# A change to a kernel

A Trainium2 kernel in raw Bass. Each change is traced through the code before it is run; then its result is given, and at the end why.

## The inputs

From the reference program:

~~~python
kernel_name = 'mk_perceiver_d1_seqx_r4_75b70d'
~~~

The reference program's inputs, by name, type and shape:

~~~text
x: float32 [2, 256, 512]
ctx_2048: float32 [2, 4096, 512]
mask_BxSx4224_bf0: bool [2, 256, 1056]
L0_xattn_wq: float32 [512, 512]
L0_xattn_wk: float32 [512, 512]
L0_xattn_wv: float32 [512, 512]
L0_xattn_wo: float32 [512, 512]
L0_attn_wq: float32 [512, 512]
L0_attn_wk: float32 [512, 512]
L0_attn_wv: float32 [512, 512]
L0_attn_wo: float32 [512, 512]
L0_attn_fq1_w: float32 [32, 32]
L0_attn_fq1_b: float32 [32]
L0_attn_fq2_w: float32 [32, 32]
L0_attn_fq2_b: float32 [32]
L0_attn_fk1_w: float32 [32, 32]
L0_attn_fk1_b: float32 [32]
L0_attn_fk2_w: float32 [32, 32]
L0_attn_fk2_b: float32 [32]
L0_attn_norm_w: float32 [32]
L0_ffn_w_gate: float32 [2048, 512]
L0_ffn_w_up: float32 [2048, 512]
L0_ffn_w_down: float32 [512, 2048]
~~~

## The kernel

This version passes the check below. Parts that the changes do not touch are left out, as marked.

~~~python
import concourse.bass as bass
from concourse import mybir
from contextlib import ExitStack
import numpy as np
B, L, D = 2, 256, 512
KV = 4096
HEADS, DK = 16, 32
FF = 2048
P = 128
QT = L // P
T4 = B * QT
DC = D // P
CH = 512
# ... lines 14 to 23 left out
ROUND = 12582912.0
# ... lines 25 to 27 left out
def perceiver_layer(nc, x, ctx, consts, xwq, xwk, xwv, xwo, awq, awk, awv, awo,
# ... lines 29 to 44 left out
    with es:
# ... lines 46 to 57 left out
        vn = slot(VN_SLOT)
# ... lines 59 to 68 left out
        probs = sb("probs", [P, QT, CH], fp32)
# ... lines 70 to 72 left out
        ident = cst[:, 0:P]
# ... lines 74 to 86 left out
        mbias = sb("mbias", [P, QT], fp32)
# ... lines 88 to 97 left out
        rndc = sb("rndc", [P, 1], fp32)
# ... lines 99 to 104 left out
        qsc = sb("qsc", [P, T4], fp32)
# ... lines 106 to 109 left out
        ps = es.enter_context(nc.psum_tensor("ps", [P, 8, 512], fp32))
        half = [ps[:, 0:4, :], ps[:, 4:8, :]]
        S = ps[:, 4:6, :]
        PV = ps[:, 6:8, :]
        TPb = ps[:, 0:2, :].rearrange("p a (k q) -> p (a k) q", q=256)
# ... lines 115 to 129 left out
        h_ready = sem("h_ready")
        full = sem("full")
        hi_done = sem("hi_done")
        lo_done = sem("lo_done")
# ... lines 134 to 145 left out
        bias_ready = sem("bias_ready")
        diff_ready = sem("diff_ready")
        probs_ready = sem("probs_ready")
# ... lines 149 to 151 left out
        kT_lo = sem("kT_lo")
# ... lines 153 to 156 left out
        pT_lo = sem("pT_lo")
# ... lines 158 to 161 left out
        a_norm = sem("a_norm")
# ... lines 163 to 197 left out
        q_rec = sem("q_rec")
        q_sc = sem("q_sc")
        q_rnd = sem("q_rnd")
# ... lines 201 to 223 left out
        h_sb = acc
        T, PA, PB, PX, U = "transpose", "product, transposed", "product", "product into x", "unit"
        R1 = [(T, XSRC[0], None, w0),
              (T, h_sb, None, hT),
# ... lines 228 to 231 left out
              (PB, hT, w0, vn),
              (T, XSRC[3], None, w1)]
        R2 = [(T, XSRC[0], None, qT),
# ... lines 235 to 240 left out
              (T, h_sb, None, hT),
              (PB, hT, w0, vn),
# ... lines 243 to 246 left out
        Q1T, K1T, V1 = w0, w1, vn
# ... lines 248 to 254 left out
        ort = wst[0:HEADS, 1, 0:B * L].rearrange("p (b n) -> p b n", b=B)
        orr = wst[0:HEADS, 1, B * L:2 * B * L].rearrange("p (b n) -> p b n", b=B)
        onorm = wst[:, 2, :].rearrange("p (e n) -> p e n", e=4)
        def o_part(b, h, v):
            if b == 0:
                return (knT, hT)[h][v][:, 3, :].rearrange("p (e n) -> p e n", e=2)
            return qT[v][:, 2 * h:2 * h + 2, 0:L]
        ROUNDS = R1 + R2 + R3
        N1, N2 = len(R1), len(R1) + len(R2)
        def fulls_before(n):
            return sum(1 if r[0] == U else 4 for r in ROUNDS[:n])
        def splits_before(n):
            return sum(4 for r in ROUNDS[:n] if r[0] in (T, PA, PB))
        def xupds_before(n):
            return sum(4 for r in ROUNDS[:n] if r[0] == PX)
        def banks_free(pe, n, m):
            if n >= 2:
                kind, unit = ROUNDS[n - 2][:2]
                if kind == U:
                    pe.wait_ge(ffn_ev, unit + 1)
                elif kind == PX:
                    pe.wait_ge(x_upd, xupds_before(n - 2) + m + 1)
                else:
# ... lines 278 to 293 stand in the diff
                banks_free(pe, n, 3)
                for blk in range(16):
                    last = nc.tensor.transpose(bank16(4 * (n % 2))[:, blk * P:(blk + 1) * P],
                                               tern[:, a % 2, blk * P:(blk + 1) * P], identb[:, :])
                last.then_inc(full, 1)
            elif kind == T and tile_ready is not None:
                done, before = tile_ready
                for t in range(T4):
                    pe.wait_ge(done, before + t + 1)
                    for c in range(DC):
                        if t == 0:
                            banks_free(pe, n, c)
                        last = nc.tensor.transpose(dst[:, c, t * P:(t + 1) * P], a[:, t, c * P:(c + 1) * P], ident)
                        if t == T4 - 1:
                            last.then_inc(full, 1)
            elif kind == T:
                for c in range(DC):
                    banks_free(pe, n, c)
                    for t in range(4):
                        last = nc.tensor.transpose(dst[:, c, t * P:(t + 1) * P], a[:, t, c * P:(c + 1) * P],
# ... lines 314 to 320 stand in the diff
                return
            if kind == U:
                act.wait_ge(full, fulls_before(n) + 1)
                nc.scalar.activation(wt8[:, a, :], bank16(4 * (n % 2)), ACT.Copy, saturate=False).then_inc(ffn_ev, 1)
                return
            for m in banks:
                act.wait_ge(full, fulls_before(n) + m + 1)
                nc.scalar.copy(dst[0][:, m, :], half[n % 2][:, m, :]).then_inc(hi_done, 1)
        def round_dve(dve, n, banks=range(4)):
            kind, _, _, dst = ROUNDS[n]
            if kind in (U, PX):
                return
            for m in banks:
                dve.wait_ge(hi_done, splits_before(n) + m + 1)
                nc.vector.tensor_tensor(dst[1][:, m, :], half[n % 2][:, m, :], raw(dst[0][:, m, :]), ALU.subtract)\
                    .then_inc(lo_done, 1)
# ... lines 337 to 340 left out
        def tile_stats(dve, which, t, n=None):
            if which == 0:
                dve.wait_ge(x_loaded[t], 16)
            else:
                dve.wait_ge(full, fulls_before(n) + t + 1)
                nc.vector.tensor_tensor(x_sb[:, t, :], x_sb[:, t, :], half[n % 2][:, t, :], ALU.add).then_inc(x_upd, 1)
# ... lines 347 to 351 left out
            nc.vector.tensor_scalar(vare[:, t:t + 1], mv[:, t, 1:2], LN_EPS, None, ALU.add).then_inc(ln_ve, 1)
        def tile_norm(dve, which, t):
            dve.wait_ge(ln_rs, T4 * which + t + 1)
            nc.vector.tensor_scalar(h_sb[:, t, :], x_sb[:, t, :], mv[:, t, 0:1], rstd[:, t:t + 1],
                                    ALU.subtract, ALU.mult).then_inc(h_ready, 1)
        def layer_norm(dve, which, n=None):
# ... lines 358 to 370 left out
        silu = probs
# ... lines 372 to 385 left out
        def butterfly(eng, t, s, lo, hi, done):
# ... lines 387 to 393 left out
            api.tensor_tensor(dst[:, :, 0, :, :], src[:, :, 0, :, :], src[:, :, 1, :, :], ALU.add).then_inc(done, 1)
            api.tensor_tensor(dst[:, :, 1, :, :], src[:, :, 0, :, :], src[:, :, 1, :, :], ALU.subtract).then_inc(done, 1)
        @block.sync
        def _(sp):
            sp.dma_start(ident, consts[:, 0:P]).then_inc(ident_loaded, 16)
# ... lines 399 to 435 left out
        def _(pool):
# ... lines 437 to 441 left out
            for f, (w, bias) in enumerate(((fq1_w, fq1_b), (fq2_w, fq2_b), (fk1_w, fk1_b), (fk2_w, fk2_b))):
                for m in range(4):
                    pool.dma_start(fwn[32 * m:32 * m + 32, f, 32 * m:32 * m + 32], w).then_inc(small_loaded, 16)
                    pool.dma_start(fb[32 * m:32 * m + 32, f:f + 1], bias.rearrange("(p a) -> p a", a=1))\
# ... lines 446 to 448 left out
            def value_low(k, par):
                pool.wait_ge(v_hi, k + 1)
                nc.gpsimd.tensor_tensor(vbuf[par][1], stage[:, par, :, :], raw(vbuf[par][0]), ALU.subtract)\
# ... lines 452 to 456 left out
            pool.wait_ge(full, fulls_before(N2 - 1))
# ... lines 458 to 460 left out
            def maps_split(u):
                pool.wait_ge(qm_hi, u + 1)
                for m in range(4):
                    rows = slice(32 * m, 32 * m + 32)
                    place = slice(u % 2 * L, (u % 2 + 1) * L)
# ... lines 466 to 470 left out
            for u in range(7):
                if u < 6:
                    maps_split(u + 2)
                b, e = u // 4, u % 4
                pool.wait_ge(o_copied, u + 1)
                nc.gpsimd.tensor_tensor(osq[:, e, b * L:(b + 1) * L], acc[:, e, b * L:(b + 1) * L],
                                        acc[:, e, b * L:(b + 1) * L], ALU.mult).then_inc(o_sq, 1)
            inverse_root(pool, 2)
            for t in range(T4):
                pool.wait_ge(x_done, 4 * t + 4)
                for s in range(4):
                    butterfly(pool, t, s, VCOLS, P, bfly_p)
        @block.tensor
        def _(pe):
            pe.wait_ge(ident_loaded, 16)
# ... lines 486 to 494 stand in the diff
                    pe.wait_ge(probs_ready, g)
                for q in range(QT):
                    for c in range(DC):
                        for j, (u, v) in enumerate(PASS):
                            last = nc.tensor.matmul(S[:, q, 0:n], qT[u][:, c, b * L + q * P:b * L + (q + 1) * P],
                                                    keys[v][:, c, :], start=(c == 0 and j == 0),
                                                    stop=(c == DC - 1 and j == 2))
                last.then_inc(scores, 1)
            def transpose_keys(k, par, load):
                pe.wait_ge(ctx_loaded[par], load)
                for c in range(DC):
                    for t in range(KT):
                        last = nc.tensor.transpose(half[0][:, c, t * P:(t + 1) * P],
                                                   stage[:, par, t, c * P:(c + 1) * P], ident)
                last.then_inc(kT_full, 1)
            def weigh(vals, kts, t0):
                for q in range(QT):
                    for t in range(kts):
                        for j, (u, v) in enumerate(PASS):
# ... lines 514 to 533 stand in the diff
                    last = nc.tensor.transpose(bank16(2)[:, blk * P:(blk + 1) * P], tern[:, par, blk * P:(blk + 1) * P],
                                               identb[:, :])
                last.then_inc(ffn_T, 1)
            def totals(n):
                pe.wait_ge(pool_init, 3)
                pe.wait_ge(ffn_abs, 4 * (n + 1))
                nc.tensor.matmul(ps[:, 4, 0:UNITS], ones[:, :], asum[:, :], start=True, stop=True).then_inc(ffn_tot, 1)
            def step(b, k, par, last_chunk=False, load=None, unit=None, after_unit=None, total=None, after_total=None):
                g = k + B
                pe.wait_ge(kT_lo, k + 1)
                if after_total is not None:
                    pe.wait_ge(ffn_sum, after_total + 1)
                score(b, g, kT, CH)
                pe.wait_ge(pT_lo, g)
                pe.wait_ge(acc_done, g - 1)
                if after_unit is not None:
                    pe.wait_ge(ffn_ev, after_unit + 1)
                if not last_chunk:
                    transpose_keys(k + 1, 1 - par, load)
                pe.wait_ge(v_lo, k)
                weigh(vbuf[1 - par], KT, 0)
                if not last_chunk:
                    pe.wait_ge(kT_lo, k + 2)
                transpose_probs(g, KT)
                if total is not None:
# ... lines 559 to 567 stand in the diff
            pe.wait_ge(acc_done, 1)
            transpose_keys(1, 1, 16)
            weigh(vn, 2, 2)
            pe.wait_ge(kT_lo, 2)
            transpose_probs(2, KT)
            step(0, 1, 1, load=32, total=0)
            pe.wait_ge(ffn_sum, 1)
            with pe.Fori(0, 2) as i:
                for s in range(2):
                    step(0, 2 * i + (2 + s), s, load=16 * i + (32, 48)[s], unit=2 * i + s, after_unit=2 * i + (s - 1))
            step(0, 6, 0, load=64, after_unit=3)
            step(0, 7, 1, load=80, total=1)
            step(1, 8, 0, load=80, after_total=1)
            with pe.Fori(0, 2) as i:
                for s in range(2):
                    step(1, 2 * i + (9 + s), 1 - s, load=16 * i + 96, unit=2 * i + (4 + s), after_unit=2 * i + (3 + s))
            step(1, 13, 1, load=128, total=2, after_unit=7)
            step(1, 14, 0, load=128, unit=8, after_total=2)
            step(1, 15, 1, last_chunk=True, unit=9)
            pe.wait_ge(pT_lo, NSTEP)
            pe.wait_ge(acc_done, NSTEP - 1)
            pe.wait_ge(v_lo, B * CPB)
            weigh(vbuf[1], KT, 0)
            pe.wait_ge(ffn_ev, 10)
            for n in range(N1, N2):
                kind, r = ROUNDS[n][0], n - N1
                if r in (0, 2, 4):
# ... lines 595 to 607 stand in the diff
                        last = nc.tensor.transpose(ps[:, 2, f * P:(f + 1) * P], fwn[:, f, :], ident)
                    last.then_inc(fw_full, 1)
            def feature_map(u, s):
                b, e = u // 4, u % 4
                src, ready, done = ((Q1T, q_prod, fq_full), (K1T, k_prod, fk_full))[s]
# ... lines 613 to 619 stand in the diff
                                                src[q][:, e, b * L:(b + 1) * L], start=(j == 0), stop=(j == 2))
                last.then_inc(done, 1)
            def feature_maps(u):
                for s in range(2):
                    feature_map(u, s)
            def lin_scores(u):
                b, e = u // 4, u % 4
                pe.wait_ge(k_lo, u + 1)
                pe.wait_ge(qm_lo, 4 * u + 4)
                if u:
                    pe.wait_ge(ls_mask, u)
                    pe.wait_ge(ls_lo, 2 * u - 1)
                for n, (kt, qt) in enumerate(BLOCKS):
                    for j, (p, q) in enumerate(PASS):
                        last = nc.tensor.matmul(ps[:, n, :], K2T[p][:, e, b * L + kt * P:b * L + (kt + 1) * P],
                                                Qm[q][:, :, u % 2 * L + qt * P:u % 2 * L + (qt + 1) * P],
# ... lines 636 to 649 left out
            def sum_squares(u):
# ... lines 651 to 657 left out
                nc.tensor.matmul(ps[0:HEADS, 3, 0:L], gather[:, DC * (3 - e):DC * (3 - e) + HEADS],
                                 osq[:, e, b * L:(b + 1) * L], start=(e == 0), stop=(e == 3)).then_inc(ss_full, 1)
            def spread_root(b, h, bank):
                pe.wait_ge(o_rec, b + 1)
                for e in (2 * h, 2 * h + 1):
                    last = nc.tensor.matmul(ps[:, bank, e % 2 * L:(e % 2 + 1) * L], spread[:, e * P:(e + 1) * P], orr[:, b, :],
                                            start=True, stop=True)
                last.then_inc(bc_full, 1)
            def transpose_out_weight(h):
                for c in (2 * h, 2 * h + 1):
                    if h:
                        pe.wait_ge(lo_done, splits_before(N2) + c - 1)
                    for t in range(4):
                        last = nc.tensor.transpose(ps[:, 6 + c % 2, t * P:(t + 1) * P], XSRC[3][:, t, c * P:(c + 1) * P], ident)
# ... lines 672 to 681 left out
            round_banks(pe, N2 - 1, range(0, 2))
            feature_map(0, 0)
            round_banks(pe, N2 - 1, range(2, 4))
# ... lines 685 to 712 left out
            split(pe, N2)
# ... lines 714 to 734 left out
            def transpose_sums(t):
                pe.wait_ge(bfly_v, 8 * t + 8)
                pe.wait_ge(bfly_p, 8 * t + 8)
                for j in range(4):
                    pe.wait_ge(x_done, min(4 * T4, 4 * t + 7 + j // 2))
                    for i in range(4 * j, 4 * j + 4):
                        last = nc.tensor.transpose(ps[:, j, i % 4 * P:(i % 4 + 1) * P], X[t % 2][:, i * P:(i + 1) * P], ident)
# ... lines 742 to 799 left out
        def _(act):
            for n in range(N1):
                round_act(act, n)
            def magnitudes(j, place, loaded, spare=0):
                act.wait_ge(w_loaded[place], loaded)
                nc.scalar.activation(tern[:, spare, :], wst[:, place, :], ACT.Abs, accum_out=asum[:, bass.ds(j, 1)])\
                    .then_inc(ffn_abs, 1)
            def unit_out(j):
                act.wait_ge(ffn_T, j + 1)
                nc.scalar.activation(wt8[:, bass.ds(j, 1), :], bank16(2).unsqueeze(1), ACT.Copy, saturate=False)\
                    .then_inc(ffn_ev, 1)
            def value_high(k, par, load, waited):
                act.wait_ge(ctx_loaded[par], load)
                if k == 0:
                    act.wait_ge(scores, B)
# ... lines 815 to 824 stand in the diff
                nc.scalar.activation(alpha[:, par, :], mdiff[:, par, :], ACT.Exp, scale=XSCALE).then_inc(alpha_ready, 1)
            def keys_high(k):
                act.wait_ge(kT_full, k + 1)
                for s in range(2):
                    nc.scalar.copy(kT[0][:, 2 * s:2 * s + 2, :], half[0][:, 2 * s:2 * s + 2, :]).then_inc(kT_hi, 1)
            def probs_high(g, kts):
                act.wait_ge(pT_full, g + 1)
                nc.scalar.copy(pT[0][:, 0:kts, :], TPb[:, 0:kts, :]).then_inc(pT_hi, 1)
            act.wait_ge(inits, 1)
            for j in range(3):
                if j == 2:
# ... lines 836 to 844 stand in the diff
                g = k + B
                value_high(k, par, load, waited)
                softmax(g, par, CH)
                if more:
                    keys_high(k + 1)
                probs_high(g, KT)
                if unit is not None:
                    unit_out(unit)
                if mags is not None:
                    magnitudes(*mags, spare=par)
            softmax(2, 0, CH)
            keys_high(1)
            probs_high(2, KT)
            act.wait_ge(ffn_abs, 2)
# ... lines 859 to 873 left out
            for n in range(N1, N2 - 1):
# ... lines 875 to 878 left out
            def map_bias(u, s):
                src, dst, bias, scale, given, used, done = (
# ... lines 881 to 884 left out
                nc.scalar.activation(dst[:, u % 2, :], ps[:, src, 0:L], ACT.Identity, bias=bias, scale=scale).then_inc(done, 1)
            def queries_high(u):
# ... lines 887 to 889 left out
                for m in range(4):
                    rows = slice(32 * m, 32 * m + 32)
                    last = nc.scalar.copy(Qm[0][rows, m, u % 2 * L:(u % 2 + 1) * L], prodQ[rows, u % 2, :])
                last.then_inc(qm_hi, 1)
            def keys_high_of(u):
                b, e = u // 4, u % 4
                act.wait_ge(k_prod, u + 1)
                nc.scalar.copy(K2T[0][:, e, b * L:(b + 1) * L], prodK[:, u % 2, :]).then_inc(k_hi, 1)
# ... lines 898 to 904 left out
            def out_copy(u):
                b, e = u // 4, u % 4
                act.wait_ge(lo_full, u + 1)
                for m in range(4):
                    rows = slice(32 * m, 32 * m + 32)
                    last = nc.scalar.copy(acc[rows, e, b * L:(b + 1) * L].rearrange("p (a n) -> p a n", a=2),
                                          ps[rows, 4:6, m * P:(m + 1) * P])
                last.then_inc(o_copied, 1)
            def root(b):
                act.wait_ge(ss_full, 4 * b + 4)
                nc.scalar.activation(ort[:, b, :], ps[0:HEADS, 3, 0:L], ACT.Sqrt, scale=1.0 / DK, bias=epsc[0:HEADS, 0:1])\
                    .then_inc(o_root, 1)
            def out_high(b, h):
                act.wait_ge(o_norm, 2 * b + h + 1)
                nc.scalar.copy(o_part(b, h, 0), onorm[:, 2 * h:2 * h + 2, b * L:(b + 1) * L]).then_inc(o_hi, 1)
# ... lines 920 to 922 left out
            round_act(act, N2 - 1, range(0, 2))
# ... lines 924 to 926 left out
            round_act(act, N2 - 1, range(2, 4))
# ... lines 928 to 934 left out
            for u in range(8):
# ... lines 936 to 940 left out
                if u >= 6:
                    for c in (2 * u - 12, 2 * u - 11):
                        act.wait_ge(full, fulls_before(N2) + c + 1)
# ... lines 944 to 951 left out
                if u == 7:
                    act.wait_ge(o_copied, 8)
                    nc.scalar.activation(osq[:, 3, L:2 * L], acc[:, 3, L:2 * L], ACT.Square).then_inc(o_sq_last, 1)
# ... lines 955 to 960 left out
            def gate_silu(t, q):
                act.wait_ge(g_full, 4 * t + q + 1)
                if 4 * t + q >= 2:
                    act.wait_ge(x_done, 4 * t + q - 1)
                nc.scalar.activation(silu[:, q % 2, :], ps[:, q % 2 * 2, :], ACT.Silu, scale=gsc[:, t:t + 1]).then_inc(g_act, 1)
            def transform_in(t):
                for j in range(4):
                    act.wait_ge(xt_full, 4 * t + j + 1)
                    if j == 0 and t:
                        act.wait_ge(y_full, 2 * t)
                    nc.scalar.copy(XT[:, 4 * j:4 * j + 4, :].rearrange("p i n -> p (i n)"), ps[:, j, :]).then_inc(xt_done, 1)
            def scale_round(t, h):
                act.wait_ge(z_amax, 6 * t + 6)
                if t:
                    act.wait_ge(z_ready, 2 * t)
                cols = slice(h * FF // 2, (h + 1) * FF // 2)
                nc.scalar.activation(zr[:, cols], Z[:, cols], ACT.Identity, scale=zmax[:, 2, t:t + 1], bias=rndc[:, 0:1])\
                    .then_inc(z_rnd, 1)
            def z_out(t, h):
                act.wait_ge(zT_full, 2 * t + h + 1)
# ... lines 981 to 993 stand in the diff
                else:
                    transform_in(t)
                if t:
                    scale_round(t - 1, 0)
                    scale_round(t - 1, 1)
                if t + 1 < T4:
                    gate_silu(t + 1, 1)
                    gate_silu(t + 1, 2)
                if t:
                    z_out(t - 1, 0)
                    z_out(t - 1, 1)
                if t + 1 < T4:
                    gate_silu(t + 1, 3)
                    transform_in(t)
# ... lines 1008 to 1012 left out
        def _(dve):
# ... lines 1014 to 1016 left out
            nc.vector.tensor_copy(identb[:, :], ident).then_inc(inits, 1)
            nc.vector.memset(nmax[:, :, :, :], -LOWEST).then_inc(inits, 1)
            nc.vector.memset(lsum[:, :, :], 0.0).then_inc(inits, 1)
            for n in range(N1):
                round_dve(dve, n)
            nc.vector.memset(epsc[:, :], RMS_EPS).then_inc(inits, 1)
            nc.vector.memset(rndc[:, :], ROUND).then_inc(inits, 1)
# ... lines 1024 to 1026 left out
            def thresholds(n):
                dve.wait_ge(ffn_tot, n + 1)
                nc.vector.tensor_reduce(wtot[:, :], ps[:, 4, 0:UNITS].rearrange("p (m q) -> p m q", q=4), AX.X, ALU.add)\
                    .then_inc(ffn_sum, 1)
                dve.wait_ge(ffn_sum, n + 1)
                nc.vector.tensor_scalar(wmean[:, :], wtot[:, :], 1.0 / (FF * D), Q_EPS, ALU.mult, ALU.max).then_inc(ffn_mean, 1)
                dve.wait_ge(ffn_mean, n + 1)
                nc.vector.tensor_scalar(thr[:, 0, :], wmean[:, :], 0.5, None, ALU.mult).then_inc(ffn_thr, 1)
                nc.vector.tensor_scalar(thr[:, 1, :], wmean[:, :], -0.5, None, ALU.mult).then_inc(ffn_thr, 1)
                dve.wait_ge(ffn_thr, 2 * n + 2)
            def ternary(j, m, place, par, reuse=True):
                if reuse:
                    dve.wait_ge(ffn_T, j - 1)
                nc.vector.tensor_scalar(tern[:, par, :], wst[:, bass.ds(place, 1), :].rearrange("p a n -> p (a n)"),
                                        thr[:, 1, bass.ds(m, 1)], None, ALU.is_lt).then_inc(ffn_neg, 1)
                dve.wait_ge(ffn_neg, j + 1)
                nc.vector.scalar_tensor_tensor(out=tern[:, par, :],
                                               in0=wst[:, bass.ds(place, 1), :].rearrange("p a n -> p (a n)"),
                                               scalar=thr[:, 0, bass.ds(m, 1)],
                                               in1=tern[:, par, :], op0=ALU.is_gt, op1=ALU.subtract)\
                    .then_inc(ffn_tern, 1)
            def running_max(b, g, par, old, n):
                dve.wait_ge(scores, g + 1)
                nc.vector.tensor_reduce(nmc[:, :], S[:, :, 0:n], AX.X, ALU.max, negate=True).then_inc(chunk_max, 1)
                dve.wait_ge(chunk_max, g + 1)
                nc.vector.tensor_tensor(nmax[:, b, par, :], nmax[:, b, old, :], nmc[:, :], ALU.min).then_inc(run_max, 1)
                dve.wait_ge(run_max, g + 1)
                nc.vector.tensor_scalar(mbias[:, :], nmax[:, b, par, :], XSCALE, None, ALU.mult).then_inc(bias_ready, 1)
                nc.vector.tensor_tensor(mdiff[:, par, :], nmax[:, b, par, :], nmax[:, b, old, :], ALU.subtract)\
                    .then_inc(diff_ready, 1)
            def keys_low(k):
                for s in range(2):
                    dve.wait_ge(kT_hi, 2 * k + s + 1)
                    last = nc.vector.tensor_tensor(kT[1][:, 2 * s:2 * s + 2, :], half[0][:, 2 * s:2 * s + 2, :],
                                                   raw(kT[0][:, 2 * s:2 * s + 2, :]), ALU.subtract)
                last.then_inc(kT_lo, 1)
            def accumulate(b, g, par):
                dve.wait_ge(alpha_ready, g + 1)
                nc.vector.tensor_tensor(lsum[:, b, :], lsum[:, b, :], alpha[:, par, :], ALU.mult).then_inc(lscaled, 1)
                dve.wait_ge(lscaled, 2 * g + 1)
                nc.vector.tensor_tensor(lsum[:, b, :], lsum[:, b, :], rsum[:, par, :], ALU.add).then_inc(lscaled, 1)
                dve.wait_ge(pv_done, g + 1)
                for q in range(QT):
                    t = QT * b + q
                    last = nc.vector.scalar_tensor_tensor(out=acc[:, t, :], in0=acc[:, t, :], scalar=alpha[:, par, q:q + 1],
                                                          in1=PV[:, q, :], op0=ALU.mult, op1=ALU.add)
                last.then_inc(acc_done, 1)
                dve.wait_ge(lscaled, 2 * g + 2)
                dve.wait_ge(acc_done, g + 1)
            def probs_low(g, kts):
                dve.wait_ge(pT_hi, g + 1)
# ... lines 1078 to 1086 stand in the diff
            dve.wait_ge(run_max, 3)
            def normalise(b):
                nc.vector.reciprocal(lres[:, b, :], lsum[:, b, :]).then_inc(lrec, 1)
                dve.wait_ge(lrec, b + 1)
                for q in range(QT):
                    t = QT * b + q
                    nc.vector.tensor_scalar(acc[:, t, :], acc[:, t, :], lres[:, b, q:q + 1], None, ALU.mult)\
                        .then_inc(a_norm, 1)
            def step(b, k, par, more=True, prev=None, unit=None, total=None):
                g = k + B
                if unit is not None:
                    ternary(*unit)
# ... lines 1099 to 1104 stand in the diff
                    accumulate(*prev)
                if total is not None:
                    thresholds(total)
                probs_low(g, KT)
            def running_max_(b, g, par, old, n):
                dve.wait_ge(scores, g + 1)
                nc.vector.tensor_reduce(nmc[:, :], S[:, :, 0:n], AX.X, ALU.max, negate=True).then_inc(chunk_max, 1)
                dve.wait_ge(chunk_max, g + 1)
                nc.vector.tensor_tensor(nmax[:, b, par, :], nmax[:, b, old, :], nmc[:, :], ALU.min).then_inc(run_max, 1)
                dve.wait_ge(run_max, g + 2)
                nc.vector.tensor_scalar(mbias[:, :], nmax[:, b, par, :], XSCALE, None, ALU.mult).then_inc(bias_ready, 1)
                nc.vector.tensor_tensor(mdiff[:, par, :], nmax[:, b, par, :], nmax[:, b, old, :], ALU.subtract)\
                    .then_inc(diff_ready, 1)
            step(0, 0, 0, prev=(1, 1, 1))
            step(0, 1, 1, total=0)
            for k in (2, 3):
                step(0, k, k % 2, unit=(k - 2, 0, k - 2, k % 2, False))
            for k in (4, 5):
                step(0, k, k % 2, unit=(k - 2, 0, k - 2, k % 2))
            step(0, 6, 0)
            step(0, 7, 1, total=1)
            step(1, 8, 0, prev=(0, 9, 1))
            with dve.Fori(0, 2) as i:
                for s in range(2):
                    step(1, 2 * i + (9 + s), 1 - s, unit=(2 * i + (4 + s), 1, 2 * i + s, 1 - s))
            step(1, 13, 1, total=2)
# ... lines 1131 to 1137 stand in the diff
            dve.wait_ge(small_loaded, 16 * 36)
            nc.vector.tensor_scalar(fbs[:, :], fb[:, 0:1], LSCALE, None, ALU.mult).then_inc(bias_scaled, 1)
            for n in range(N1, N2 - 1):
                round_dve(dve, n)
                if ROUNDS[n][0] == PX:
                    layer_norm(dve, 1, n)
                    dve.wait_ge(fw_hi, 1)
                    nc.vector.tensor_tensor(fwT[:, 1, :, :], ps[:, 2, :].rearrange("p (f n) -> p f n", f=4),
                                            raw(fwT[:, 0, :, :]), ALU.subtract).then_inc(fw_lo, 1)
            def map_product(u, s):
                src, f1, bias, dst, given, used, parts, done = (
                    (6, f1q, 1, prodQ, fq_bias, qm_lo, 4, q_prod), (7, f1k, 3, prodK, fk_bias, k_lo, 1, k_prod))[s]
                dve.wait_ge(given, u + 1)
                if u >= 2:
                    dve.wait_ge(used, parts * (u - 1))
                nc.vector.scalar_tensor_tensor(out=dst[:, u % 2, :], in0=ps[:, src, L:2 * L], scalar=fb[:, bias:bias + 1],
                                               in1=f1[:, u % 2, :], op0=ALU.add, op1=ALU.mult).then_inc(done, 1)
            def mask_scores(u):
                dve.wait_ge(ls_full, u + 1)
                nc.vector.tensor_tensor(masked[:, u % 2, :, :].rearrange("p a (m n) -> p (a m) n", n=P),
                                        ps[:, 0:2, :].rearrange("p a (m n) -> p (a m) n", n=P),
                                        smask.unsqueeze(1).to_broadcast([P, 8, P]), ALU.mult).then_inc(ls_mask, 1)
# ... lines 1160 to 1169 left out
            def out_norm(b, h, bank):
                dve.wait_ge(bc_full, 2 * b + h + 1)
                nc.vector.scalar_tensor_tensor(out=onorm[:, 2 * h:2 * h + 2, b * L:(b + 1) * L],
                                               in0=acc[:, 2 * h:2 * h + 2, b * L:(b + 1) * L], scalar=nwc[:, 0:1],
                                               in1=ps[:, bank, :].rearrange("p (e n) -> p e n", e=2),
                                               op0=ALU.mult, op1=ALU.mult).then_inc(o_norm, 1)
            def out_low(b, h):
                dve.wait_ge(o_hi, 2 * b + h + 1)
                nc.vector.tensor_tensor(o_part(b, h, 1), onorm[:, 2 * h:2 * h + 2, b * L:(b + 1) * L], raw(o_part(b, h, 0)),
                                        ALU.subtract).then_inc(o_lo, 1)
            def keys_split(u):
                cols = slice(u // 4 * L, (u // 4 + 1) * L)
# ... lines 1182 to 1184 left out
            round_dve(dve, N2 - 1, range(0, 2))
            map_product(0, 0)
            round_dve(dve, N2 - 1, range(2, 4))
# ... lines 1188 to 1195 left out
            for u in range(8):
# ... lines 1197 to 1203 left out
                if u >= 6:
                    for c in (2 * u - 12, 2 * u - 11):
                        dve.wait_ge(hi_done, splits_before(N2) + c + 1)
                        nc.vector.tensor_tensor(w0[1][:, c, :], ps[:, 6 + c % 2, :], raw(w0[0][:, c, :]), ALU.subtract)\
                            .then_inc(lo_done, 1)
# ... lines 1209 to 1215 left out
                    out_low(0, u - 6)
            tile_stats(dve, 2, 0, N2 + 1)
            inverse(1)
            tile_stats(dve, 2, 1, N2 + 1)
            for h in range(2):
                out_norm(1, h, 6 + h)
            for h in range(2):
                out_low(1, h)
            def quantise(t):
                dve.wait_ge(h_ready, 2 * T4 + t + 1)
                nc.vector.tensor_reduce(amax[:, t:t + 1], h_sb[:, t, :], AX.X, ALU.max, apply_absolute_value=True).then_inc(q_amax, 1)
                dve.wait_ge(q_amax, t + 1)
                nc.vector.tensor_scalar(rsc[:, t:t + 1], amax[:, t:t + 1], Q_EPS, 1.0 / QB, ALU.max, ALU.mult).then_inc(q_clip, 1)
                dve.wait_ge(q_clip, t + 1)
                nc.vector.reciprocal(qsc[:, t:t + 1], rsc[:, t:t + 1]).then_inc(q_rec, 1)
# ... lines 1231 to 1238 stand in the diff
            def gate_times_up(t, q):
                dve.wait_ge(g_act, 4 * t + q + 1)
                dve.wait_ge(u_full, 4 * t + q + 1)
                if q == 0 and t >= 2:
                    dve.wait_ge(xt_full, 4 * (t - 1))
                nc.vector.tensor_tensor(X[t % 2][:, q * QF:(q + 1) * QF], ps[:, q % 2 * 2 + 1, :], silu[:, q % 2, :], ALU.mult)\
                    .then_inc(x_done, 1)
            def sums(t, s):
                if s == 0:
                    dve.wait_ge(x_done, 4 * t + 4)
                butterfly(dve, t, s, 0, VCOLS, bfly_v)
            def z_scales(t):
                for h in range(2):
                    dve.wait_ge(y_full, 2 * t + h + 1)
                    nc.vector.tensor_reduce(zhalf[:, h:h + 1], Z[:, h * FF // 2:(h + 1) * FF // 2], AX.X, ALU.max,
# ... lines 1254 to 1257 left out
                nc.vector.tensor_scalar(zmax[:, 1, t:t + 1], zmax[:, 0, t:t + 1], zmax[:, 3, t:t + 1], Q_EPS, ALU.mult, ALU.max)\
# ... lines 1259 to 1262 left out
                nc.vector.tensor_scalar(zmax[:, 2, t:t + 1], zmax[:, 2, t:t + 1], zmax[:, 3, t:t + 1], QB, ALU.mult, ALU.mult)\
                    .then_inc(z_amax, 1)
                nc.vector.tensor_scalar(zmax[:, 1, t:t + 1], zmax[:, 1, t:t + 1], wmean[:, 2:3], 1.0 / QB, ALU.mult, ALU.mult)\
                    .then_inc(z_t, 1)
            def z_quantise(t, h):
                dve.wait_ge(z_rnd, 2 * t + h + 1)
                if t:
                    dve.wait_ge(zT_full, 2 * t)
                cols = slice(h * FF // 2, (h + 1) * FF // 2)
                nc.vector.tensor_scalar(zq[:, cols], zr[:, cols], ROUND, QB - 1, ALU.subtract, ALU.min).then_inc(z_ready, 1)
            def finish(t):
                dve.wait_ge(z_t, t + 1)
                dve.wait_ge(dn_full, t + 1)
                nc.vector.scalar_tensor_tensor(out=x_sb[:, t, :], in0=ps[:, down_bank(t), :], scalar=zmax[:, 1, t:t + 1],
                                               in1=x_sb[:, t, :], op0=ALU.mult, op1=ALU.add).then_inc(y_out, 1)
# ... lines 1278 to 1292 stand in the diff
            sums(0, 1)
            for t in range(T4):
                if t == T4 - 1:
                    for s in (2, 3):
                        sums(t, s)
                if t:
                    z_scales(t - 1)
                if t + 1 < T4:
                    gate_times_up(t + 1, 0)
                    sums(t, 2)
                if t:
                    z_quantise(t - 1, 0)
                    z_quantise(t - 1, 1)
                if t + 1 < T4:
                    gate_times_up(t + 1, 1)
# ... lines 1308 to 1335 left out
def kernel(**inputs):
# ... lines 1337 to 1345 left out
    o = nc.dram_tensor("out_x", (B, L, D), mybir.dt.float32, kind="ExternalOutput").ap()
# ... lines 1347 to 1349 left out
~~~

## The check

Each version is built for the chip and then run in the instruction-level simulator with its race detector on. The run must end, and the outputs must be finite and agree with the reference within bounds. A version can fail by a data race, a semaphore race, a deadlock, NaN or inf, wrong values, a read of memory that it has not written, or a refusal by the build. The simulator fills memory that was never written with NaN and refuses most reads of bytes that still belong to an earlier tile. The race detector takes semaphore waits and drains, with what follows from them, as order. Queue order serves between TensorE's matmuls and transposes, except in the row-tile case below; on another engine it does not order a compute instruction's write after an earlier compute instruction's read, whatever the distance. It also counts as data races, when nothing orders them, two engines on one PSUM bank and 32-partition quadrant, reads included; two matmuls from different row tiles of one tiling mode into one bank and quadrant; and two Pool instructions in which different Q7 cores both read or both write the same 16 partitions, the cores being counted from each operand's start partition. A wait on an engine's compute instruction covers its earlier compute instructions. Most reads of SBUF or PSUM bytes last written under another tensor's name are refused, padding included.

## Change 1, to the kernel above

~~~diff
--- before.py
+++ after.py
@@ -278,16 +278,18 @@
                     pe.wait_ge(lo_done, splits_before(n - 2) + m + 1)
         def split(pe, n):
             pe.wait_ge(lo_done, splits_before(n + 1))
-        def round_banks(pe, n, banks):
+        def round_banks(pe, n, banks, fresh=None):
             _, a, b, _ = ROUNDS[n]
             for m in banks:
                 banks_free(pe, n, m)
                 for c in range(DC):
+                    if m == 0 and fresh is not None:
+                        pe.wait_ge(lo_done, splits_before(fresh) + c + 1)
                     for j, (u, v) in enumerate(((0, 0), (0, 1), (1, 0))):
                         last = nc.tensor.matmul(half[n % 2][:, m, :], a[u][:, c, m * P:(m + 1) * P], b[v][:, c, :],
                                                 start=(c == 0 and j == 0), stop=(c == DC - 1 and j == 2))
                 last.then_inc(full, 1)
-        def round_pe(pe, n, tile_ready=None):
+        def round_pe(pe, n, tile_ready=None, fresh=None):
             kind, a, b, _ = ROUNDS[n]
             dst = half[n % 2]
             if kind == U:
@@ -314,7 +316,7 @@
                                                    ident)
                     last.then_inc(full, 1)
             else:
-                round_banks(pe, n, range(4))
+                round_banks(pe, n, range(4), fresh)
         def round_act(act, n, banks=range(4)):
             kind, a, _, dst = ROUNDS[n]
             if kind == PX:
@@ -486,9 +488,7 @@
             for n in range(N1):
                 if n in (0, 2, 4, 7):
                     pe.wait_ge(w_loaded[(0, 2, 4, 7).index(n)], 16)
-                if n in (3, 5, 6):
-                    split(pe, {3: 1, 5: 2, 6: 4}[n])
-                round_pe(pe, n, tile_ready=(h_ready, 0) if n == 1 else None)
+                round_pe(pe, n, tile_ready=(h_ready, 0) if n == 1 else None, fresh={3: 1, 5: 2, 6: 4}.get(n))
             PASS = ((0, 0), (0, 1), (1, 0))
             def score(b, g, keys, n):
                 if g is not None:
@@ -514,20 +514,14 @@
                             last = nc.tensor.matmul(PV[:, q, :], pT[u][:, t, q * P:(q + 1) * P], vals[v][:, t0 + t, :],
                                                     start=(t == 0 and j == 0), stop=(t == kts - 1 and j == 2))
                 last.then_inc(pv_done, 1)
-            def transpose_probs(g, kts):
+            def transpose_probs(g, kts, at=0):
                 pe.wait_ge(probs_ready, g + 1)
                 for t in range(kts):
                     for q in range(QT):
-                        last = nc.tensor.transpose(TPb[:, t, q * P:(q + 1) * P], probs[:, q, t * P:(t + 1) * P], ident)
+                        last = nc.tensor.transpose(TPb[:, t, q * P:(q + 1) * P], probs[:, q, at + t * P:at + (t + 1) * P], ident)
                 last.then_inc(pT_full, 1)
-            def own(g):
+            def own_score(g):
                 score(g, g if g else None, [knT[v][:, :, g * L:(g + 1) * L] for v in range(2)], L)
-                if g == 1:
-                    pe.wait_ge(pT_lo, 1)
-                    transpose_keys(0, 0, 16)
-                    weigh(vn, 2, 0)
-                    pe.wait_ge(kT_lo, 1)
-                transpose_probs(g, 2)
             def transpose_unit(j, par):
                 pe.wait_ge(ffn_tern, j + 1)
                 for blk in range(16):
@@ -559,9 +553,16 @@
                     totals(total)
                 if unit is not None:
                     transpose_unit(unit, par)
+            pe.wait_ge(lo_done, splits_before(7) + 2)
+            own_score(0)
+            transpose_keys(0, 0, 16)
+            own_score(1)
+            pe.wait_ge(kT_lo, 1)
+            transpose_probs(0, 2)
             split(pe, 7)
-            own(0)
-            own(1)
+            pe.wait_ge(pT_lo, 1)
+            weigh(vn, 2, 0)
+            transpose_probs(1, 2, L)
             pe.wait_ge(kT_lo, 1)
             score(0, 2, kT, CH)
             pe.wait_ge(pT_lo, 2)
@@ -595,13 +596,11 @@
                     pe.wait_ge(w_loaded[r // 2], 16 * 5)
                 if kind == U:
                     pe.wait_ge(ffn_tern, ROUNDS[n][1] + 1)
-                if r in (5, 8):
-                    split(pe, N1 + {5: 3, 8: 7}[r])
                 if r == 8:
                     pe.wait_ge(fw_lo, 1)
                 if r == 10:
                     continue
-                round_pe(pe, n, tile_ready={3: (a_norm, 0), 7: (h_ready, T4)}.get(r))
+                round_pe(pe, n, tile_ready={3: (a_norm, 0), 7: (h_ready, T4)}.get(r), fresh={5: N1 + 3, 8: N1 + 7}.get(r))
                 if r == 6:
                     pe.wait_ge(small_loaded, 16 * 36)
                     for f in range(4):
@@ -613,7 +612,9 @@
                 if u:
                     pe.wait_ge(ready, u)
                 else:
-                    split(pe, (N2 - 2, N2 - 1)[s])
+                    split(pe, N2 - 2)
+                if s and u < 4:
+                    pe.wait_ge(lo_done, splits_before(N2 - 1) + e + 1)
                 for f in range(2):
                     for j, (p, q) in enumerate(PASS):
                         last = nc.tensor.matmul(ps[:, 6 + s, f * L:(f + 1) * L], fwT[:, p, 2 * s + f, :],
@@ -815,10 +816,10 @@
                 else:
                     act.wait_ge(pv_done, waited)
                 nc.scalar.copy(vbuf[par][0], stage[:, par, :, :]).then_inc(v_hi, 1)
-            def softmax(g, par, n):
+            def softmax(g, par, n, at=0):
                 act.wait_ge(bias_ready, g + 1)
                 for q in range(QT):
-                    last = nc.scalar.activation(probs[:, q, 0:n], S[:, q, 0:n], ACT.Exp, bias=mbias[:, q:q + 1],
+                    last = nc.scalar.activation(probs[:, q, at:at + n], S[:, q, 0:n], ACT.Exp, bias=mbias[:, q:q + 1],
                                                 scale=XSCALE, accum_out=rsum[:, par, q:q + 1])
                 last.then_inc(probs_ready, 1)
                 act.wait_ge(diff_ready, g + 1)
@@ -836,9 +837,9 @@
                     act.wait_ge(ffn_abs, 1)
                 magnitudes(j, j, 32, spare=j % 2)
             softmax(0, 0, L)
+            keys_high(0)
+            softmax(1, 1, L, L)
             probs_high(0, 2)
-            softmax(1, 1, L)
-            keys_high(0)
             value_high(0, 0, 16, None)
             probs_high(1, 2)
             def step(k, par, load, waited, more=True, unit=None, mags=None):
@@ -981,13 +982,19 @@
                 if t:
                     act.wait_ge(dn_full, t)
                 nc.scalar.copy(zT[:, 8 * h:8 * h + 8, :].rearrange("p i n -> p (i n)"), bank_b16(z_bank(t, h))).then_inc(zT_done, 1)
+            def tokens_round(t):
+                act.wait_ge(q_rec, t + 1)
+                nc.scalar.activation(h_sb[:, t, :], h_sb[:, t, :], ACT.Identity, scale=qsc[:, t:t + 1], bias=rndc[:, 0:1])\
+                    .then_inc(q_rnd, 1)
+            tokens_round(0)
+            tokens_round(1)
             tokens_out(0)
             for q in range(4):
+                if q < 2:
+                    tokens_round(q + 2)
+                gate_silu(0, q)
                 if q < 3:
-                    gate_silu(0, q)
                     tokens_out(q + 1)
-                else:
-                    gate_silu(0, q)
             for t in range(T4):
                 if t + 1 < T4:
                     gate_silu(t + 1, 0)
@@ -1078,9 +1085,9 @@
                 nc.vector.tensor_tensor(pT[1][:, 0:kts, :], TPb[:, 0:kts, :], raw(pT[0][:, 0:kts, :]), ALU.subtract)\
                     .then_inc(pT_lo, 1)
             running_max(0, 0, 0, 1, L)
+            keys_low(0)
+            running_max(1, 1, 1, 0, L)
             probs_low(0, 2)
-            running_max(1, 1, 1, 0, L)
-            keys_low(0)
             accumulate(0, 0, 0)
             probs_low(1, 2)
             nc.vector.tensor_copy(nmax[:, 0, 1, :], nmax[:, 0, 0, :]).then_inc(run_max, 1)
@@ -1099,6 +1106,8 @@
                 running_max_(b, g, par, 1 - par, CH)
                 if more:
                     keys_low(k + 1)
+                else:
+                    ternary(10, 2, 2, 0)
                 if prev is None:
                     accumulate(b, g - 1, 1 - par)
                 else:
@@ -1131,7 +1140,6 @@
             normalise(0)
             step(1, 14, 0, unit=(8, 2, 0, 0))
             step(1, 15, 1, more=False, unit=(9, 2, 1, 1))
-            ternary(10, 2, 2, 0)
             ternary(11, 2, 3, 1)
             accumulate(B - 1, NSTEP - 1, 1)
             normalise(1)
@@ -1231,8 +1239,7 @@
                 nc.vector.tensor_scalar(gsc[:, t:t + 1], rsc[:, t:t + 1], wmean[:, 0:1], None, ALU.mult).then_inc(scales, 1)
                 nc.vector.tensor_scalar(zmax[:, 3, t:t + 1], rsc[:, t:t + 1], wmean[:, 1:2], float(FF) ** -0.5, ALU.mult, ALU.mult)\
                     .then_inc(scales, 1)
-                dve.wait_ge(q_rec, t + 1)
-                nc.vector.tensor_scalar(h_sb[:, t, :], h_sb[:, t, :], qsc[:, t:t + 1], ROUND, ALU.mult, ALU.add).then_inc(q_rnd, 1)
+            def quantised(t):
                 dve.wait_ge(q_rnd, t + 1)
                 dve.wait_ge(scales, 2 * t + 2)
                 nc.vector.tensor_scalar(hq[:, t, :], h_sb[:, t, :], ROUND, QB - 1, ALU.subtract, ALU.min).then_inc(hq_ready, 1)
@@ -1278,15 +1285,19 @@
             tile_norm(dve, 2, 0)
             quantise(0)
             tile_norm(dve, 2, 1)
+            quantised(0)
             quantise(1)
             tile_stats(dve, 2, 2, N2 + 1)
+            quantised(1)
             tile_stats(dve, 2, 3, N2 + 1)
             tile_norm(dve, 2, 2)
+            quantise(2)
             gate_times_up(0, 0)
-            quantise(2)
             tile_norm(dve, 2, 3)
+            quantised(2)
+            quantise(3)
             gate_times_up(0, 1)
-            quantise(3)
+            quantised(3)
             gate_times_up(0, 2)
             gate_times_up(0, 3)
             sums(0, 0)
~~~

### Trace

1. The hunks in order.
- `round_banks`/`round_pe`: optional `fresh`. While m == 0, PE waits `lo_done` chunk by chunk.
- `round_pe`, else branch: passes `fresh`.
- R1 loop: `split` for n = 3, 5, 6 becomes `fresh` 1, 2, 4.
- `transpose_probs`: column offset `at`. `own` becomes `own_score`.
- PE opening of the attention is reordered: S (banks 4, 5), half[0], TPb, PV (banks 6, 7).
- R2 loop: `split` for r = 5, 8 becomes `fresh`.
- `feature_map`: per-chunk `lo_done` wait for s = 1.
- ACT: `softmax` gets `at`; `keys_high(0)` moves up, `probs_high(0, 2)` moves down.
- ACT: new `tokens_round(t)`, in place on h_sb, with qsc, rndc, q_rec, q_rnd.
- DVE: `keys_low(0)` and `running_max(1...)` precede `probs_low(0, 2)`.
- DVE: `ternary(10, 2, 2, 0)` moves into step 15.
- DVE: `quantise` is split into `quantise` and `quantised`, interleaved anew.

2. Does `fresh` cover each chunk read? `round_dve` writes `dst[1][:, m, :]` after `hi_done`, and increments `lo_done` once per bank. A transpose round puts chunk c in bank c. At m = 0, c = 0 the wait is `splits_before(fresh) + 1`, and at c = 3 it is `+ 4`, which equals the old split. For m = 1..3 everything is already waited for. `banks_free` still precedes each bank. Closed for product rounds.

3. Could a round with `fresh` be T or U and so ignore it? n = 6 is `(PB, hT, w0, vn)` and r = 8 is `(PB, hT, w0, vn)`. Rows n = 3, 5 and r = 5 are left out. Their old splits stood immediately before rounds that consume split operands, which fits products (r = 5 being the product into x). The printed lines show no contradiction.

4. First score. Round 7 is odd, so it fills half[1], banks 4..7. `pe.wait_ge(lo_done, splits_before(7) + 2)` means banks 4 and 5 have been read by DVE, and by ACT before it through `hi_done`. `own_score(0)` writes S, banks 4 and 5 only. ACT and DVE may still read 6 and 7, which are different banks. Closed.

5. `transpose_keys(0, 0, 16)` writes banks 0..3. Their last round is 6, and its splits are below `splits_before(7)`. It waits `ctx_loaded[0]` 16. Next `own_score(1)` waits `probs_ready` 1: softmax 0 has read S, and `bias_ready` before it covers the reduction of S. Then `kT_lo` 1 frees banks 0..3 before `transpose_probs(0, 2)`. `split(pe, 7)` stands before `weigh(vn, 2, 0)` writes banks 6 and 7. `pT_lo` 1 precedes both the weigh and `transpose_probs(1, 2, L)`.

6. Do the three queues still meet?
- ACT: softmax 0, `kT_full` 1, softmax 1 (`bias_ready` 2), `pT_full` 1, value_high (`scores` 2), `pT_full` 2.
- DVE: `scores` 1, `kT_hi` 1 and 2, `scores` 2, `pT_hi` 1, `pv_done` 1, `pT_hi` 2.
- PE: score 0, key transpose, score 1 after `probs_ready` 1, then `kT_lo` 1, transpose, `pT_lo` 1, weigh, transpose.

No edge points backward, so there is no deadlock.

7. Small buffers. Does `running_max(1...)` overwrite mbias while softmax 0 reads it? It waits `scores` 2, whose matmuls followed `probs_ready` 1. Closed. probs: softmax 0 fills columns 0:256 and softmax 1 fills 256:512, so softmax 1 does not disturb the pending transposes of g = 0. `probs[:, q, at + t * P:at + (t + 1) * P]` with at = 256, t = 1 gives 384:512, in bounds. softmax 2 needs `bias_ready` 3, hence `scores` 3, which PE issues after both probs transposes. pT[0] is rewritten after `pT_full` 2, behind the first weigh.

8. Could kT share bytes with knT? `keys_high(0)` now may run while `own_score(1)` reads `knT`; before, the key transpose followed that score. The definition of kT is left out. `value_high` with k == 0 waits `scores` B, which suggests that vbuf rather than kT takes over a score operand; that wait remains. This stays an open risk.

9. `feature_map`. If R2 has 11 rounds, as `if r == 10: continue` beside `round_banks(pe, N2 - 1, ...)` indicates, N2 = 19. Round 17 is in banks 4..7 and round 18 in banks 0..3. `split(pe, N2 - 2)` frees banks 6 and 7 for both maps. For s = 1, `src[q][:, e, ...]` reads chunk e: u = 0 waits +1, u = 3 waits +4, and u = 4..7 revisits chunks already waited for.

10. Who frees banks 0..3 before `lin_scores(0)` now? It waits `k_lo` 1. That follows `k_hi`, from `act.wait_ge(k_prod, u + 1)`, and `k_prod` comes from DVE's `map_product(0, 1)`. The printed DVE order has `round_dve(dve, N2 - 1, range(2, 4))` right after `map_product(0, 0)`; the line for (0, 1) falls among those left out after it. A wait on an engine's compute instruction covers its earlier compute instructions, so the evacuation is ordered. Closed as far as printed.

11. `ternary(10, 2, 2, 0)` in step 15 waits `ffn_T` 9. PE transposes unit 8 at the end of its step 14, before the scores of step 15 that `running_max_` needed. tern[:, 0] is free, since unit 9 uses slot 1. All `ffn_abs` magnitudes, which use tern as spare output, precede `totals(2)` at step 13. The counts `ffn_neg` 11 and `ffn_tern` 11 stay in sequence, and thr for m = 2 exists since step 13. Closed.

12. `tokens_round`. The operands are fp32 SBUF, scale and bias [P, 1], legal for an ACTIVATE (the Trainium skill's ScalarE page gives func(scale * in + bias)). `q_rec` t + 1 is signalled by DVE after the `h_sb` norm, the amax read and the rndc memset, so all are covered. `quantised` waits `q_rnd` t + 1, then reads h_sb. The page says this affine is one fused multiply-add, where the old path was two ALU operations. A rare tie could move by one quantum, as `scale_round` already accepts; not a gross error.

13. Counts: `quantised(0)` before `quantise(1)` needs `scales` 2; `quantised(2)` before `quantise(3)` needs 6. Both are met. `quantise(t)` waits `h_ready` 9..12, each after its `tile_norm`.

14. Cycle? ACT waits `q_rec` 1, 2, then `tokens_out(0)`, then `q_rec` 3. DVE reaches quantise 2 after `q_rnd` 2 and the x product banks, before `gate_times_up(0, 0)`. ACT then runs silu 0 and tokens_out 1, then `q_rec` 4, which DVE gives after `gate_times_up(0, 0)` and `q_rnd` 3. Token 3 still follows `gate_times_up(0, 1)`, as before. `ln_rs` for which = 2 comes from Pool's `inverse_root(pool, 2)`. PE's order there is left out; the printed lines close no cycle.

15. Weighing: no printed line leads to a fault. The riskiest new access is `own_score(0)` writing banks 4 and 5 before round 7 is wholly split, closed by `pe.wait_ge(lo_done, splits_before(7) + 2)`. What remains open is the slot behind kT and the omitted PE order around the tokens. The forecast is a pass.

Verdict before the run: it passes the check (chance of passing: 82 in 100).

### Result

The version passed the check.

## Why change 1 passed

A near version failed with a data race:

~~~text
RaceCondition: Single-core race (core 0)
WRITE(probs) without proper synchronization with prior op READ(probs) which is PE instruction #289, but this WRITE is only synchronized with PE instructions through #288.
Prior Instruction I-711 :  PE Matmult wait:S[probs_ready]>=1 out=[dt.float32@ps_set:[[4096, 128], [1, 128]]] in=[dt.float32@cst_set:[[924, 128], [1, 128]], dt.float32@probs_set:[[1024, 128], [1, 128]]] start_tensor_calc=True stop_tensor_calc=True is_transpose=True tile_size=(128, 128) tile_position=(0, 0) 
[cut]
~~~

From that version to this one:

~~~diff
--- before.py
+++ after.py
@@ -515,9 +515,9 @@
                                                     start=(t == 0 and j == 0), stop=(t == kts - 1 and j == 2))
                 last.then_inc(pv_done, 1)
-            def transpose_probs(g, kts):
+            def transpose_probs(g, kts, at=0):
                 pe.wait_ge(probs_ready, g + 1)
                 for t in range(kts):
                     for q in range(QT):
-                        last = nc.tensor.transpose(TPb[:, t, q * P:(q + 1) * P], probs[:, q, t * P:(t + 1) * P], ident)
+                        last = nc.tensor.transpose(TPb[:, t, q * P:(q + 1) * P], probs[:, q, at + t * P:at + (t + 1) * P], ident)
                 last.then_inc(pT_full, 1)
             def own_score(g):
@@ -563,5 +563,5 @@
             pe.wait_ge(pT_lo, 1)
             weigh(vn, 2, 0)
-            transpose_probs(1, 2)
+            transpose_probs(1, 2, L)
             pe.wait_ge(kT_lo, 1)
             score(0, 2, kT, CH)
@@ -817,8 +817,8 @@
                     act.wait_ge(pv_done, waited)
                 nc.scalar.copy(vbuf[par][0], stage[:, par, :, :]).then_inc(v_hi, 1)
-            def softmax(g, par, n):
+            def softmax(g, par, n, at=0):
                 act.wait_ge(bias_ready, g + 1)
                 for q in range(QT):
-                    last = nc.scalar.activation(probs[:, q, 0:n], S[:, q, 0:n], ACT.Exp, bias=mbias[:, q:q + 1],
+                    last = nc.scalar.activation(probs[:, q, at:at + n], S[:, q, 0:n], ACT.Exp, bias=mbias[:, q:q + 1],
                                                 scale=XSCALE, accum_out=rsum[:, par, q:q + 1])
                 last.then_inc(probs_ready, 1)
@@ -839,5 +839,5 @@
             softmax(0, 0, L)
             keys_high(0)
-            softmax(1, 1, L)
+            softmax(1, 1, L, L)
             probs_high(0, 2)
             value_high(0, 0, 16, None)
~~~

The change lets `softmax(1, 1, L, L)` run before PE has finished `transpose_probs(0, 2)`. Earlier, `own(0)` issued its transposes before score 1, and ACT ran `probs_high(0, 2)`, which waits `pT_full` 1, before softmax 1.

Now PE issues `own_score(1)` first and those transposes later. Softmax 1 waits `bias_ready` 2, which follows from `scores` 2. That covers PE only through score 1. The offset carries the safety: softmax 0 fills probs columns 0:256 and softmax 1 fills 256:512, through `probs[:, q, at:at + n]`. `transpose_probs(1, 2, L)` reads them back at `at + t * P`, that is 256:384 and 384:512.

The near version has the same order without the offset. Its message reports WRITE(probs) against a READ(probs) by PE instruction #289, a transpose with `wait:S[probs_ready]>=1`, while the write is ordered only through #288. That fits the first transpose of g = 0 right after the `kT_lo` wait. The writing instruction is cut off, and is likely the Exp of `softmax(1, 1, L)`. The deciding rule comes from the check and the message: a write needs a semaphore path after an earlier read of the same bytes on another engine.

Softmax 2 overwrites both halves, but needs `scores` 3, which PE issues after both transposes.

The trace in hindsight. The forecast was right. Step 7 decided it, with disjoint columns and the `scores` 3 chain; steps 5 and 6 supply the new order. Step 14 is false in part: "Token 3 still follows `gate_times_up(0, 1)`, as before" holds for `quantised(3)`, but `quantise(3)` now stands before that call. No cycle follows from this.

Steps 3, 8, 10 and 14 rested partly on left-out lines: rows of ROUNDS, the bytes behind kT, the place of `map_product(0, 1)`, and PE's order around the tokens. The pass settles these doubts for the simulator. It also bounds the rounding doubt of step 12 within the check's tolerance for the tested inputs. Nothing here was run on a chip.

To carry over. When a reorder lets a producer write its next result in SBUF before the consumer's reads of the previous one are covered by its waits, check that the two results occupy disjoint bytes, with the same offset on the write and the read. Then check that the first later write over both ranges waits for both reads.
